# A change to a kernel

A Trainium2 kernel in raw Bass. Each change is traced through the code before it is run; then its result is given, and at the end why.

## The inputs

The reference program's inputs, by name, type and shape:

~~~text
x: float32 [3125, 128]
src: int32 [100000]
dst: int32 [100000]
edge_attr_16: float32 [100000, 16]
edge_attr_6: float32 [100000, 6]
L0_gnn_W: float32 [128, 128]
L0_gnn_a: float32 [4, 80]
L1_gnn_W_neigh: float32 [128, 128]
L1_gnn_b_neigh: float32 [128]
L1_gnn_W_self: float32 [128, 128]
L1_gnn_b_self: float32 [128]
L2_gnn_Wg: float32 [128, 128]
L2_gnn_Ws: float32 [128, 128]
L2_gnn_bg: float32 [128]
L2_gnn_W1: float32 [128, 512]
L2_gnn_b1: float32 [512]
L2_gnn_W2: float32 [512, 512]
L2_gnn_b2: float32 [512]
L2_gnn_W3: float32 [512, 128]
L2_gnn_b3: float32 [128]
L3_gnn_W: float32 [128, 128]
L3_gnn_b: float32 [128]
L3_gnn_We: float32 [6, 128]
L3_gnn_be: float32 [128]
~~~

## The kernel

This version passes the check below. Parts that the changes do not touch are left out, as marked.

~~~python
import concourse.bass as bass
from concourse import mybir
from contextlib import ExitStack
FP32 = mybir.dt.float32
BF16 = mybir.dt.bfloat16
FP16 = mybir.dt.float16
I32 = mybir.dt.int32
ALU = mybir.AluOpType
ACT = mybir.ActivationFunctionType
AX = mybir.AxisListType.X
ds = bass.ds
N = 3125
E = 100000
F = 128
# ... lines 15 to 18 left out
TS = 96
NT = -(-N // TS)
LAST = N - TS * (NT - 1)
NPAD = NT * TS
EP, EC = 125, 800
# ... lines 24 to 36 stand in the diff
E6C = 3 * EF3
OCOL = TS + E6C
HCOL = 64
FAR = 20000.0
# ... lines 41 to 47 left out
class Steps:
    def __init__(self, eng, sem):
        self.eng, self.sem, self.n, self.at = eng, sem, 0, 0
    def done(self, ins):
        ins.then_inc(self.sem, 1)
        self.n += 1
    def wait(self):
        self.eng.wait_ge(self.sem, self.at + self.n)
    def __call__(self, ins):
        self.done(ins)
        self.wait()
def gnn_stack(nc, x, src, dst, ea16, ea6, W0, a0, Wn, bn, Wsf, bs, Wg, Ws, bg, W1, b1, W2, b2, W3, b3, W4, b4, We, be, out):
    ctx = ExitStack()
    with ctx:
        def sb(name, shape, dt=FP32):
            return ctx.enter_context(nc.sbuf_tensor(name, shape, dt))
        def sem(name):
            return ctx.enter_context(nc.semaphore(name))
# ... lines 66 to 68 left out
        records = dram("records", [CH * NC, W])
        counts = dram("counts", [NT, TS, DW], FP16)
        arenaA = sb("arenaA", [128, NC * W])
        arenaB = sb("arenaB", [128, EC * W])
        arenaC = sb("arenaC", [128, 6 * EC + 500])
        ident = sb("ident", [128, 128])
        identb = sb("identb", [128, 128], BF16)
        ones = sb("ones", [128, 128])
# ... lines 77 to 85 stand in the diff
        xT, esum = arenaD[:, 0:NPAD], arenaD[:, NPAD:2 * NPAD]
        w0s = sb("w0s", [F, F])
        w0T = sb("w0T", [F, F])
        ablk = sb("ablk", [F, 2 * HEADS])
        edgeblk = sb("edgeblk", [128, 8 * HEADS])
        wcat = sb("wcat", [F, F + 2 * HEADS])
        wnT = sb("wnT", [F, F])
        wsT = sb("wsT", [F, F])
        wgs = sb("wgs", [F, 2, F])
        w4s = sb("w4s", [F, F])
        wext = sb("wext", [128, F])
        brow1 = sb("brow1", [2, F])
        brow3 = sb("brow3", [1, F])
# ... lines 99 to 107 stand in the diff
        smalls = sb("smalls", [128, 2, 48])
        ea16s = arenaA[0:EP, 0:EC * EF0]
        rec = arenaB[0:EP, :].rearrange("p (c w) -> p c w", w=W)
# ... lines 111 to 118 stand in the diff
        HE = EC // 2 * EF3
        ysflat = ys[:, :, :].rearrange("p t f -> p (t f)")
        e6h = [ysflat[0:EP, 0:HE], esum[0:EP, 0:HE]]
# ... lines 122 to 138 stand in the diff
        zerow = arenaC[:, 6 * EC - BANK:6 * EC]
        lut = arenaD[0:TS, 2 * NPAD - NC * 6:2 * NPAD].bitcast(BF16).rearrange("p (c h) -> p c h", h=12)
        o = 0
        stat = arenaC[:, o:o + UN * GR * 64].bitcast(BF16).rearrange("p (s f) -> p s f", f=128); o += UN * GR * 64
        statf = arenaC[:, o:o + UN * GR * TS].rearrange("p (s f) -> p s f", f=TS); o += UN * GR * TS
# ... lines 144 to 158 left out
        BW = BT * TS
# ... lines 160 to 163 left out
        acc = [ctx.enter_context(nc.psum_tensor(f"acc{b}", [128, BANK], FP32)) for b in range(8)]
        psT = acc[7][0:TS, 0:256].bitcast(BF16).rearrange("p (j e) -> p j e", j=GR)
        psS = acc[7][:, 256:256 + GR * HEADS * 3]
        ld_ends, ld_x, ld_e16, ld_e6, ld_w, ld_w2, ld_w3 = (
            sem(n) for n in ("ld_ends", "ld_x", "ld_e16", "ld_e6", "ld_w", "ld_w2", "ld_w3"))
        pool_step, pool_passed, consts, sent_done, e6_split = (sem(n) for n in ("pool_step", "pool_passed", "consts", "sent_done", "e6_split"))
        prep_in, prep_out = sem("prep_in"), sem("prep_out")
# ... lines 171 to 185 stand in the diff
        xh_ready, halves_ready, xT_in, xT_ready = (sem(n) for n in ("xh_ready", "halves_ready", "xT_in", "xT_ready"))
        tile_used, neigh_out, deg_in, deg_out = (sem(n) for n in ("tile_used", "neigh_out", "deg_in", "deg_out"))
        blk_ready, blk_used, out_done = sem("blk_ready"), sem("blk_used"), sem("out_done")
        mlp_in, mlp_out = sem("mlp_in"), sem("mlp_out")
        TURNS = NG // UN
        block = ctx.enter_context(nc.Block())
        @block.sync
        def _(sp):
            for lo, hi in ((0, 112), (112, EP)):
                sp.dma_start(srci[lo:hi, :], src.rearrange("(p c) -> p c", p=EP)[lo:hi, :]).then_inc(ld_ends, 16)
                sp.dma_start(dsti[lo:hi, :], dst.rearrange("(p c) -> p c", p=EP)[lo:hi, :]).then_inc(ld_ends, 16)
            sp.wait_ge(consts, 1)
            sp.dma_start(xs[0:TS, 0:NT - 1, :], x[0:TS * (NT - 1), :].rearrange("(t p) f -> p t f", p=TS)).then_inc(ld_x, 16)
            sp.dma_start(xs[0:LAST, NT - 1, :], x[TS * (NT - 1):N, :]).then_inc(ld_x, 16)
            sp.dma_start(w0s[:, :], W0).then_inc(ld_w, 16)
# ... lines 201 to 204 left out
            for j in range(8):
                sp.dma_start(edgeblk[EF0 * j:EF0 * j + EF0, HEADS * j:HEADS * j + HEADS],
                             a0[:, 2 * HF:2 * HF + EF0].rearrange("h d -> d h"), allow_slow_non_contiguous=True).then_inc(ld_w, 16)
            for lo, hi in ((0, 112), (112, EP)):
                sp.dma_start(ea16s[lo:hi, :], ea16.rearrange("(p c) d -> p (c d)", p=EP)[lo:hi, :]).then_inc(ld_e16, 16)
# ... lines 210 to 218 stand in the diff
                            (brow1[1:2, :], bs.rearrange("(a f) -> a f", a=1)),
                            (brow3[0:1, :], b3.rearrange("(a f) -> a f", a=1)),
                            (bcol[:, 0:1], bg.rearrange("(p a) -> p a", a=1)),
# ... lines 222 to 227 left out
                sp.dma_start(to, frm, allow_slow_non_contiguous=True).then_inc(ld_w2, 16)
            for k in range(TP):
                sp.wait_ge(piece_ready, k + 1)
                sp.dma_start(table[k * TT * TS:(k + 1) * TT * TS, :].rearrange("(t p) f -> p t f", p=TS),
                             tpiece).then_inc(piece_done, 16)
# ... lines 233 to 245 stand in the diff
                sp.dma_start(to, frm).then_inc(ld_w3, 16)
            for lay in range(3):
                if lay:
                    sp.wait_ge(tile_used, NT * lay)
                sp.dma_start(ring0, counts[0, :, :]).then_inc(count_in[AR], 16)
                for s in range(AR):
                    sp.dma_start(ring[:, s, :], counts[1 + s, :, :]).then_inc(count_in[s], 16)
                with sp.Fori(1, (NT - 1) // AR) as i:
                    for s in range(AR):
                        sp.wait_ge(tile_used, i * AR + (NT * lay + 2 + s - AR))
                        sp.dma_start(ring[:, s, :],
                                     counts[ds(i * AR + (1 + s), 1), :, :].rearrange("t p d -> p (t d)")).then_inc(count_in[s], 16)
            sp.wait_ge(x_ready, 4)
            sp.dma_start(out[0:TS * (NT - 1), :].rearrange("(t p) f -> p t f", p=TS), xs[0:TS, 0:NT - 1, :]).then_inc(out_done, 16)
            sp.dma_start(out[TS * (NT - 1):N, :], xs[0:LAST, NT - 1, :]).then_inc(out_done, 16)
            sp.wait_ge(out_done, 32)
        @block.gpsimd
        def _(pool):
# ... lines 264 to 270 left out
            nc.gpsimd.memset(zerob[:, :], 0.0).then_inc(consts, 1)
            step.done(nc.gpsimd.memset(ones[:, :], 1.0))
            step.done(nc.gpsimd.memset(ident[:, :], 0.0))
            step.done(nc.gpsimd.memset(degsel[:, :], 0.0))
            step(nc.gpsimd.memset(tril[:, :], 1.0))
            step.done(nc.gpsimd.affine_select(out=tril[:, :], in_=tril[:, :], compare_op=ALU.is_gt, fill=0.0,
# ... lines 277 to 288 stand in the diff
            pool.sem_inc(consts, 1)
            pool.wait_ge(ld_e6, 64)
            for k in range(2):
                e = e6h[k].rearrange("p (c d) -> p c d", d=EF3)
                to = recb[:, k * (EC // 2):(k + 1) * (EC // 2), :]
                for part in range(3):
                    at = 2 * R_E6 + EF3 * part
# ... lines 296 to 311 stand in the diff
                    pool.sem_inc(pool_passed, 1)
                    for s in range(HALF):
# ... lines 314 to 325 stand in the diff
                c0 = i * SLOTS + k * GR
                step(nc.gpsimd.tensor_copy(
                    rowid[:, k * GR:(k + 1) * GR],
                    recs[:, ds(c0, GR), R_DST:R_DST + 1].rearrange("p c w -> p (c w)").bitcast(I32)))
                pool.sem_inc(pool_passed, 1)
# ... lines 331 to 336 left out
            with pool.Fori(1, TURNS) as i:
                step.at = i * UN - UN
                for k in range(UN):
                    pool.wait_ge(msg_ready, i * UN + (k + 1 - UN))
                    gather(i, k)
        @block.tensor
        def _(pe):
            pe.wait_ge(consts, 2)
            pe.wait_ge(ld_w, 16 * (1 + 2 * HEADS + 8))
            nc.tensor.transpose(acc[0][:, 0:F], w0s[:, :], ident[:, :]).then_inc(prep_in, 1)
# ... lines 347 to 349 left out
            nc.tensor.transpose(acc[2][:, 0:F], wnT[:, :], ident[:, :]).then_inc(prep_in, 1)
            nc.tensor.transpose(acc[3][:, 0:F], wsT[:, :], ident[:, :]).then_inc(prep_in, 1)
            pe.wait_ge(prep_out, 4)
            pe.wait_ge(ld_x, 32)
            def turn_x(q, first):
                if q == 8:
                    pe.wait_ge(xT_ready, first + 1)
# ... lines 357 to 362 left out
            for t in range(NT):
                if t >= 4:
                    pe.wait_ge(prep_out, 4 + t - 3)
# ... lines 366 to 373 stand in the diff
                    last = nc.tensor.transpose(acc[5][:, k * EP:(k + 1) * EP], ein[:, k * 128:(k + 1) * 128], ident[0:EP, 0:EP])
                last.then_inc(eT_in, 1)
                pe.wait_ge(eT_out, i + 1)
                for k in range(4):
                    last = nc.tensor.matmul(acc[6][0:EP, k * 32:(k + 1) * 32], eT[:, k * EP:(k + 1) * EP], edgeblk[:, :],
# ... lines 379 to 382 left out
            pe.wait_ge(lut_in, 1)
# ... lines 384 to 386 left out
            last.then_inc(lut_pe, 1)
            pe.wait_ge(lut_act, 1)
            for k in range(24):
                if k >= 4:
                    pe.wait_ge(lut_act, k - 2)
                nc.tensor.matmul(acc[k % 4][0:TS, 0:NC // 2], s3T[:, k // 2, :], inTile[:, (k % 2) * (NC // 2):(k % 2 + 1) * (NC // 2)],
                                 start=True, stop=True).then_inc(lut_pe, 1)
            pe.wait_ge(lut_act, 25)
            pe.wait_ge(el_out, EC // 32)
            pe.wait_ge(prep_out, 4 + NT)
            pe.wait_ge(offs_read, 1)
            pe.wait_ge(zero_ready, 1)
            for b in range(7):
                last = nc.tensor.matmul(acc[b][:, :], zerob[:, :], zerow[:, :].bitcast(BF16)[:, 0:BANK], start=True, stop=False, skip_group_check=True)
            def turn_stat(i, k):
                pe.wait_ge(stat_ready, i * UN + k + 1)
                if not (isinstance(i, int) and i * UN + k == 0):
                    pe.wait_ge(looked, i * UN + k)
                for j in range(GR):
                    last = nc.tensor.transpose(psT[:, j, :], stat[:, (k % UN) * GR + j, 0:TS], identb[:, :])
                last.then_inc(turned, 1)
            def look_up(i, k):
                pe.wait_ge(dT_ready, i * UN + k + 1)
                for j in range(GR):
                    c = (i * UN + k) * GR + j
# ... lines 412 to 439 stand in the diff
            turn(0)
            with pe.Fori(1, TURNS - 1) as i:
                turn(i)
            turn(TURNS - 1, last=True)
            for lay in range(3):
# ... lines 445 to 458 left out
                def count_tile(k, tile, start):
                    for h, half in enumerate((xh, xl)):
                        for b, (at, n) in enumerate(DB):
                            last = nc.tensor.matmul(acc[b][:, 0:n], half[:, ds(k, 1), :].rearrange("p t f -> p (t f)"),
                                                    tile[:, at:at + n], start=start and h == 0, stop=False,
                                                    skip_group_check=True)
# ... lines 465 to 472 left out
                for q in range(NB):
                    tiles = range(q * BT, min(NT, q * BT + BT))
                    n = len(tiles) * TS
                    cols = slice(q * BW, q * BW + n)
                    if lay == 1:
                        at = 9 * q
# ... lines 479 to 515 left out
        def _(act):
# ... lines 517 to 530 left out
            for t in range(NT):
# ... lines 532 to 537 left out
                nc.scalar.copy(ssrc[:, t, :], acc[t % 4][0:TS, TW:TW + HEADS]).then_inc(prep_out, 1)
            act.wait_ge(ld_e16, 32)
            def edge_logits(i):
                nc.scalar.copy(ein[:, :], ea16s[:, ds(i * 512, 512)]).then_inc(ein_ready, 1)
                act.wait_ge(eT_in, i + 1)
                nc.scalar.copy(eT[:, :], acc[5][:, 0:4 * EP]).then_inc(eT_out, 1)
                act.wait_ge(el_in, i + 1)
                nc.scalar.copy(rec[:, ds(i * 32, 32), R_EA:R_EA + HEADS],
                               acc[6][0:EP, 0:128].rearrange("p (c h) -> p c h", h=HEADS)).then_inc(el_out, 1)
# ... lines 547 to 551 left out
            def copy_stat(i, k):
                act.wait_ge(turned, i * UN + k + 1)
                s = (k % UN) * GR
                nc.scalar.copy(dT[:, s:s + GR, :], psT[:, :, :]).then_inc(dT_ready, 1)
# ... lines 556 to 584 stand in the diff
                        copy_stat(i, k + 2)
# ... lines 586 to 593 stand in the diff
            last.then_inc(lut_act, 1)
            for k in range(24):
                act.wait_ge(lut_pe, k + 2)
                last = nc.scalar.copy(lut[:, (k % 2) * (NC // 2):(k % 2 + 1) * (NC // 2), k // 2], acc[k % 4][0:TS, 0:NC // 2])
# ... lines 598 to 606 stand in the diff
            turn(0)
            with act.Fori(1, TURNS - 1) as i:
                turn(i)
            turn(TURNS - 1, last=True)
            act.wait_ge(main_done, NC)
# ... lines 612 to 616 left out
            for lay in range(4):
# ... lines 618 to 625 left out
                if lay != 1:
                    act.wait_ge(tile_used, NT * (lay + 1))
                    for b, (at, n) in enumerate(DB):
                        nc.scalar.mul(neT[:, at:at + n], acc[b][:, 0:n], 1.0 / XS).then_inc(neigh_out, 1)
                else:
                    for q in range(NB):
                        n = min(NPAD - q * BW, BW)
                        at = 9 * q
                        act.wait_ge(mlp_in, at + 1)
                        nc.scalar.activation(h0[:, 0:n], acc[7][:, 0:n], ACT.Relu, bias=bcol[:, 0:1]).then_inc(mlp_out, 1)
                        for m in range(KH):
                            act.wait_ge(mlp_in, at + 2 + m)
                            nc.scalar.activation(h1[:, m, 0:n], acc[m][:, 0:n], ACT.Tanh, bias=bcol[:, 1 + m:2 + m]).then_inc(mlp_out, 1)
                        for m in range(KH):
                            act.wait_ge(mlp_in, at + 6 + m)
                            nc.scalar.activation(h2[:, m, 0:n], acc[4 + m][:, 0:n], ACT.Tanh, bias=bcol[:, 1 + KH + m:2 + KH + m]).then_inc(mlp_out, 1)
        @block.vector
        def _(dve):
            step = Steps(dve, dve_step)
# ... lines 645 to 687 stand in the diff
                if part < 2:
                    step(V.tensor_tensor(ssrc[:, :, :], ssrc[:, :, :], s3[:, :, :, part], ALU.subtract))
            step(V.memset(mf[0:1, 0, :], 0.0))
# ... lines 691 to 713 stand in the diff
            dve.wait_ge(maps_ready, 1)
            dve.wait_ge(consts, 3)
            dve.wait_ge(recs_in, 16)
            V.memset(zerow[:, :], 0.0).then_inc(zero_ready, 1)
            def stat_group(i, k):
# ... lines 719 to 728 stand in the diff
                z = smalls[:, k % 2, 0:16]
                z3 = z.rearrange("p (j h) -> p j h", h=HEADS)
                dve.wait_ge(src_logits, i * UN + k + 1)
                V.tensor_reduce(z, psS[:, :].rearrange("p (a b) -> p a b", b=3), AX, ALU.add).then_inc(looked, 1)
# ... lines 733 to 741 left out
                V.tensor_tensor(z3, z3, m.rearrange("p (j a) -> p j a", a=1).to_broadcast([128, GR, HEADS]), ALU.subtract).then_inc(shifted, 1)
            def messages(i, k):
# ... lines 744 to 751 left out
                if not (isinstance(i, int) and i * UN + k < 2):
                    dve.wait_ge(main_done, (i * UN + k) * GR - GR)
# ... lines 754 to 757 left out
            def one_hot(i, k, j):
# ... lines 759 to 761 left out
                V.tensor_scalar(hot[j], iotad[:, :], recs[:, ds(c, 1), R_DC:R_DC + 1].rearrange("p c w -> p (c w)"),
                                None, ALU.is_equal).then_inc(hot_ready, 1)
# ... lines 764 to 781 left out
            before = step.n
            with dve.Fori(1, TURNS - 1) as i:
                step.at = i * PER_TURN - PER_TURN
                turn(i)
                assert step.n == before + PER_TURN
# ... lines 787 to 793 stand in the diff
            V.tensor_scalar(scr, yr, 0.0, None, ALU.min).then_inc(elu_in, 1)
            dve.wait_ge(elu_in, 1)
            step(V.scalar_tensor_tensor(yr, yr, 0.0, xr, ALU.max, ALU.add))
            dve.wait_ge(elu_exp, 1)
            step(V.scalar_tensor_tensor(yr, scr, -1.0, yr, ALU.add, ALU.add))
            def wide(v):
                return v.rearrange("p (t a) -> p t a", a=1).to_broadcast([TS, NT, F])
            def norm():
# ... lines 802 to 806 left out
                V.tensor_scalar(st[0:TS, 0, :], st[0:TS, 0, :], 1.0 / F, EPS, ALU.mult, ALU.add).then_inc(root_in, 1)
            for lay in range(4):
# ... lines 809 to 811 left out
                V.tensor_tensor(xr, xr, wide(st[0:TS, 2, :]), ALU.mult).then_inc(x_ready, 1)
# ... lines 813 to 816 left out
                V.scalar_tensor_tensor(xl, xr, XS, xh, ALU.mult, ALU.subtract).then_inc(halves_ready, 1)
# ... lines 818 to 858 left out
~~~

## The check

Each version is built for the chip and then run in the instruction-level simulator with its race detector on. The run must end, and the outputs must be finite and agree with the reference within bounds. A version can fail by a data race, a semaphore race, a deadlock, NaN or inf, wrong values, a read of memory that it has not written, or a refusal by the build. The simulator fills memory that was never written with NaN and refuses most reads of bytes that still belong to an earlier tile. The race detector takes semaphore waits and drains, with what follows from them, as order. Queue order serves between TensorE's matmuls and transposes, except in the row-tile case below; on another engine it does not order a compute instruction's write after an earlier compute instruction's read, whatever the distance. It also counts as data races, when nothing orders them, two engines on one PSUM bank and 32-partition quadrant, reads included; two matmuls from different row tiles of one tiling mode into one bank and quadrant; and two Pool instructions in which different Q7 cores both read or both write the same 16 partitions, the cores being counted from each operand's start partition. A wait on an engine's compute instruction covers its earlier compute instructions. Most reads of SBUF or PSUM bytes last written under another tensor's name are refused, padding included.

## Change 1, to the kernel above

~~~diff
--- before.py
+++ after.py
@@ -24,13 +24,17 @@
 CH = 128
 GR = 4
 UN = 4
-NC = -(-(E // CH + NT) // (GR * UN)) * GR * UN
+NBIN = 2 * NT
+NC = -(-(E // CH + NBIN) // (GR * UN)) * GR * UN
 NG = NC // GR
 SLOTS = GR * UN
 BANK = 512
 DW = 3136
 DB = [(b * BANK, min(BANK, DW - b * BANK)) for b in range(-(-DW // BANK))]
-CEN = 1562
+HB = 3
+LOW = HB * BANK
+HW_ = DW - LOW
+BLOCKS = [64, 96, 160, 240, 240]
 W = 16
 R_DST, R_DC, R_SL, R_EA, R_E6 = 0, 1, 2, 3, 7
 TW = F + HEADS
@@ -77,9 +81,9 @@
         zerob = sb("zerob", [128, 128], BF16)
         tril = sb("tril", [128, 128])
         degsel = sb("degsel", [128, F])
-        iotad = sb("iotad", [128, DW], FP16)
+        iotad = sb("iotad", [128, HW_], FP16)
         iotas = sb("iotas", [128, TS], BF16)
-        binid = sb("binid", [128, NT])
+        binid = sb("binid", [128, NBIN])
         xs = sb("xs", [128, NT, F])
         ys = sb("ys", [128, NT, F])
         arenaD = sb("arenaD", [128, 2 * NPAD])
@@ -99,9 +103,10 @@
         bcol = sb("bcol", [F, 1 + 2 * KH])
         ssrc = sb("ssrc", [TS, NT, HEADS])
         s3 = sb("s3", [TS, NT, HEADS, 3], BF16)
-        bins = sb("bins", [128, 8, NT])
-        binsi = sb("binsi", [128, NT], I32)
-        tmap = sb("tmap", [1, 3, NC + 1], I32)
+        bins = sb("bins", [128, 6, NBIN])
+        carry = sb("carry", [EP, NBIN])
+        binsi = sb("binsi", [128, NBIN], I32)
+        tmap = sb("tmap", [1, 2, NC + 1], I32)
         st = sb("st", [128, 3, NT])
         places = sb("places", [EP, 2, SLOTS], I32)
         rowid = sb("rowid", [128, SLOTS], I32)
@@ -111,8 +116,14 @@
         recb = arenaB[0:EP, :].bitcast(BF16).rearrange("p (c w) -> p c w", w=2 * W)
         parts = [arenaC[0:EP, k * EC:(k + 1) * EC] for k in range(6)]
         srci, dsti = parts[0].bitcast(I32), parts[1].bitcast(I32)
-        mask, cum, srcf, tidf, pos, zero = parts
-        posi, parti = parts[5].bitcast(I32), parts[1].bitcast(I32)
+        srcf, half, tidf, work, pos = parts[0], parts[1], parts[2], parts[3], parts[4]
+        posi = parts[5].bitcast(I32)
+        MB = max(BLOCKS)
+        binb = parts[0][:, 0:EC // 2].bitcast(BF16)
+        masks = [parts[0][:, EC // 2 + k * MB // 2:EC // 2 + (k + 1) * MB // 2] for k in range(2)]
+        cums = [parts[1][:, k * MB:(k + 1) * MB] for k in range(2)]
+        zero = parts[2][:, 0:MB]
+        whole = [parts[2][:, (k + 1) * MB:(k + 2) * MB].bitcast(I32) for k in range(2)]
         eT = arenaC[:, 6 * EC:6 * EC + 4 * EP]
         ein = xT[0:EP, 0:512]
         batch = xT[0:EP, 512:512 + 2 * SLOTS * W].rearrange("p (h s w) -> p h s w", h=2, s=SLOTS)
@@ -122,17 +133,20 @@
         TP = 3
         TT = NT // TP
         tpiece = ysflat[0:TS, HE:HE + TT * TW].rearrange("p (t w) -> p t w", w=TW)
-        SP_ = 24
-        sent = esum[:, HE:HE + NC // SP_ * W].rearrange("p (c w) -> p c w", w=W)
+        SC = (NPAD - HE) // W
+        PADS = -(-NC // SC)
+        sent = esum[:, HE:HE + SC * W].rearrange("p (c w) -> p c w", w=W)
         mf = arenaC[0:NT, 0:3 * (NC + 1)].rearrange("p (k c) -> p k c", k=3)
         s3T = arenaC[0:NT, 3 * (NC + 1):3 * (NC + 1) + 6 * TS].bitcast(BF16).rearrange("p (k s) -> p k s", k=12)
+        assert 3 * (NC + 1) + 6 * TS <= 5 * EC
         inTile = arenaC[0:NT, 6 * EC:6 * EC + NC // 2].bitcast(BF16)
         endc = bins[0:NT, 0, 0:2]
+        beside = bins[0:NT, 1, 0:NT]
         recs = arenaA[:, :].rearrange("p (c w) -> p c w", w=W)
         recsb = arenaA[:, :].bitcast(BF16).rearrange("p (c w) -> p c w", w=2 * W)
-        hot = [arenaB[:, s * DW // 2:(s + 1) * DW // 2].bitcast(FP16) for s in range(GR)]
-        o = GR * DW // 2
-        stage = arenaB[0:TS, o:o + DW].bitcast(FP16); o += DW
+        hot = [arenaB[:, s * HW_ // 2:(s + 1) * HW_ // 2].bitcast(FP16) for s in range(GR)]
+        o = GR * HW_ // 2
+        stage = arenaB[0:TS, o:o + DW // 2].bitcast(FP16); o += DW // 2
         msg = arenaB[:, o:o + 2 * GR * F].rearrange("p (s f) -> p s f", f=F); o += 2 * GR * F
         gt = arenaB[:, o:o + SLOTS * TW].rearrange("p (s w) -> p s w", w=TW); o += SLOTS * TW
         assert o <= EC * W
@@ -171,15 +185,17 @@
         piece_ready, piece_done = sem("piece_ready"), sem("piece_done")
         ein_ready, eT_in, eT_out, el_in, el_out = (sem(n) for n in ("ein_ready", "eT_in", "eT_out", "el_in", "el_out"))
         dve_step, act_step, act_passed = sem("dve_step"), sem("act_step"), sem("act_passed")
-        totals_ready, prefix_in, rank_done = (sem(n) for n in ("totals_ready", "prefix_in", "rank_done"))
+        totals_ready, prefix_in = (sem(n) for n in ("totals_ready", "prefix_in"))
         maps_ready, recs_in = sem("maps_ready"), sem("recs_in")
         scattered = [sem(f"scattered{h}") for h in range(2)]
         gathered = [sem(f"gathered{s}") for s in range(SLOTS)]
         stat_ready, statf_ready, turned, dT_ready = (sem(n) for n in ("stat_ready", "statf_ready", "turned", "dT_ready"))
         src_logits, looked, shifted, exped, msg_ready = (sem(n) for n in ("src_logits", "looked", "shifted", "exped", "msg_ready"))
-        hot_ready, main_done, evac_done, stage_free, stored = (
-            sem(n) for n in ("hot_ready", "main_done", "evac_done", "stage_free", "stored"))
-        lut_in, lut_pe, lut_act, banks_free = (sem(n) for n in ("lut_in", "lut_pe", "lut_act", "banks_free"))
+        hot_ready, main_done, copied, six_out, six_zero, released = (
+            sem(n) for n in ("hot_ready", "main_done", "copied", "six_out", "six_zero", "released"))
+        half_out, half_stored, half_free = ([sem(f"{n}{h}") for h in ("low", "high")] for n in ("out_", "stored_", "free_"))
+        ranked = sem("ranked")
+        lut_in, lut_pe, lut_act = (sem(n) for n in ("lut_in", "lut_pe", "lut_act"))
         offs_read, zero_ready, chunk_ids, esum_ready = (sem(n) for n in ("offs_read", "zero_ready", "chunk_ids", "esum_ready"))
         count_in = [sem(f"count_in{s}") for s in range(AR + 1)]
         elu_in, elu_exp, root_in, root_out, x_ready = (sem(n) for n in ("elu_in", "elu_exp", "root_in", "root_out", "x_ready"))
@@ -210,9 +226,10 @@
                 for k in range(2):
                     sp.dma_start(e6h[k][lo:hi, :],
                                  ea6.rearrange("(p c) d -> p (c d)", p=EP)[lo:hi, k * HE:(k + 1) * HE]).then_inc(ld_e6, 16)
-            for k in range(SP_):
-                sp.dma_start(records.rearrange("(p c) w -> p c w", c=NC)[:, k * (NC // SP_):(k + 1) * (NC // SP_), :],
-                             sent).then_inc(sent_done, 16)
+            for k in range(PADS):
+                n = min(SC, NC - k * SC)
+                sp.dma_start(records.rearrange("(p c) w -> p c w", c=NC)[:, k * SC:k * SC + n, :],
+                             sent[:, 0:n, :]).then_inc(sent_done, 16)
             for to, frm in ((wnT[:, :], Wn), (wsT[:, :], Wsf),
                             (wgs[:, 0, :], Wg), (wgs[:, 1, :], Ws), (w4s[:, :], W4),
                             (brow1[0:1, :], bn.rearrange("(a f) -> a f", a=1)),
@@ -233,13 +250,14 @@
             for h in range(2):
                 sp.wait_ge(scattered[h], 8 * EC)
             sp.dma_start(arenaA[:, :], records.rearrange("(p c) w -> p (c w)", c=NC)).then_inc(recs_in, 16)
-            sp.sem_inc(stage_free, 2)
+            for h in range(2):
+                sp.sem_inc(half_free[h], 1)
             with sp.Fori(0, NT) as t:
-                sp.wait_ge(evac_done, t + 1)
-                sp.dma_start(counts[ds(t, 1), :, :].rearrange("t p d -> p (t d)"),
-                             stage[:, ds((t % 2) * DW, DW)]).then_inc(stored, 16)
-                sp.wait_ge(stored, t * 16 + 16)
-                sp.sem_inc(stage_free, 1)
+                for h, (lo, hi) in enumerate(((0, LOW), (LOW, DW))):
+                    sp.wait_ge(half_out[h], t + 1)
+                    sp.dma_start(counts[ds(t, 1), :, lo:hi].rearrange("t p d -> p (t d)"), stage[:, lo:hi]).then_inc(half_stored[h], 16)
+                    sp.wait_ge(half_stored[h], t * 16 + 16)
+                    sp.sem_inc(half_free[h], 1)
             sp.wait_ge(main_done, NC)
             sp.wait_ge(msg_ready, NG)
             for to, frm in ((w1s, W1), (w2s, W2.rearrange("(k p) n -> p k n", p=F)), (w3s, W3.rearrange("(k p) n -> p k n", p=F))):
@@ -277,12 +295,12 @@
                                               base=0, pattern=[[1, 128]], channel_multiplier=-1))
             step.done(nc.gpsimd.affine_select(out=degsel[:, :], in_=degsel[:, :], compare_op=ALU.not_equal, fill=1.0,
                                               base=-OCOL, pattern=[[0, F]], channel_multiplier=1))
-            step.done(nc.gpsimd.iota(binid[:, :], pattern=[[1, NT]], base=0, channel_multiplier=0,
+            step.done(nc.gpsimd.iota(binid[:, :], pattern=[[1, NBIN]], base=0, channel_multiplier=0,
                                      allow_small_or_imprecise_dtypes=True))
             step(nc.gpsimd.affine_select(out=ident[:, :], in_=ident[:, :], compare_op=ALU.not_equal, fill=1.0,
                                          base=0, pattern=[[-1, 128]], channel_multiplier=1))
             nc.gpsimd.tensor_copy(identb[:, :], ident[:, :]).then_inc(consts, 1)
-            step.done(nc.gpsimd.iota(iotad[:, :], pattern=[[1, DW]], base=-CEN, channel_multiplier=0,
+            step.done(nc.gpsimd.iota(iotad[:, :], pattern=[[1, HW_]], base=0, channel_multiplier=0,
                                      allow_small_or_imprecise_dtypes=True))
             step(nc.gpsimd.iota(iotas[:, :], pattern=[[1, TS]], base=0, channel_multiplier=0,
                                      allow_small_or_imprecise_dtypes=True))
@@ -296,16 +314,12 @@
                     step(nc.gpsimd.tensor_copy(to[:, :, at:at + EF3], e))
                     if part < 2:
                         step(nc.gpsimd.tensor_tensor(e, e, to[:, :, at:at + EF3], ALU.subtract))
-            pool.wait_ge(sent_done, 16 * SP_)
-            pool.wait_ge(rank_done, 1)
-            nc.gpsimd.iota(mf[:, 1, :], pattern=[[1, NC + 1]], base=0, channel_multiplier=0,
-                           allow_small_or_imprecise_dtypes=True).then_inc(chunk_ids, 1)
-            pool.wait_ge(el_out, EC // 32)
+            pool.wait_ge(sent_done, 16 * PADS)
             HALF = SLOTS
             def scatter(i):
                 for h in range(2):
                     c0 = i * (2 * HALF) + h * HALF
-                    if not isinstance(i, int):
+                    if not (isinstance(i, int) and i == 0):
                         pool.wait_ge(scattered[h], i * (16 * HALF))
                     step.done(nc.gpsimd.tensor_copy(places[:, h, :], posi[:, ds(c0, HALF)]))
                     step(nc.gpsimd.tensor_copy(batch[:, h, :, :], rec[:, ds(c0, HALF), :]))
@@ -314,12 +328,25 @@
                         nc.gpsimd.indirect_dma_start(
                             out=records, out_offset=bass.IndirectOffsetOnAxis(ap=places[:, h, s:s + 1], axis=0),
                             in_=batch[:, h, s, :], in_offset=None).then_inc(scattered[h], 16)
-            scatter(0)
-            with pool.Fori(1, EC // (2 * HALF)) as i:
-                step.at = i * 4 - 4
-                scatter(i)
-            step.n += 2 * (EC // HALF) - 8
+            start = 0
+            before = step.n
+            for blk, cols in enumerate(BLOCKS):
+                pool.wait_ge(ranked, blk + 1)
+                pool.wait_ge(el_out, (start + cols) // 32)
+                if start + cols == EC:
+                    nc.gpsimd.iota(mf[:, 1, :], pattern=[[1, NC + 1]], base=0, channel_multiplier=0,
+                                   allow_small_or_imprecise_dtypes=True).then_inc(chunk_ids, 1)
+                first, end = start // (2 * HALF), (start + cols) // (2 * HALF)
+                if blk == 0:
+                    scatter(0)
+                    first = 1
+                step.n = before + 4
+                with pool.Fori(first, end) as i:
+                    step.at = i * 4 - 4
+                    scatter(i)
+                start += cols
             step.at = 0
+            step.n = before + 2 * (EC // HALF)
             pool.wait_ge(recs_in, 16)
             pool.wait_ge(piece_done, 16 * TP)
             def gather(i, k):
@@ -366,8 +393,8 @@
                 nc.tensor.matmul(acc[t % 4][0:TS, 0:F + 2 * HEADS], xT[:, t * TS:(t + 1) * TS], wcat[:, :],
                                  start=True, stop=True).then_inc(prep_in, 1)
             pe.wait_ge(totals_ready, 1)
-            nc.tensor.matmul(acc[4][0:EP, 0:NT], tril[0:EP, 0:EP], bins[0:EP, 0, :], start=True, stop=True)
-            nc.tensor.matmul(acc[4][:, 64:64 + NT], ones[0:EP, :], bins[0:EP, 0, :], start=True, stop=True).then_inc(prefix_in, 1)
+            nc.tensor.matmul(acc[4][0:EP, 0:NBIN], tril[0:EP, 0:EP], bins[0:EP, 0, :], start=True, stop=True)
+            nc.tensor.matmul(acc[4][:, 128:128 + NBIN], ones[0:EP, :], bins[0:EP, 0, :], start=True, stop=True).then_inc(prefix_in, 1)
             def edge_logits(i):
                 pe.wait_ge(ein_ready, i + 1)
                 for k in range(4):
@@ -412,28 +439,42 @@
                     last = nc.tensor.matmul(psS[:, j * 12:(j + 1) * 12], dT[:, (k % UN) * GR + j, :],
                                             lut[:, ds(c, 1), :].rearrange("p c h -> p (c h)"), start=True, stop=True)
                 last.then_inc(src_logits, 1)
-            def main(i, k, chunks):
-                pe.wait_ge(msg_ready, i * UN + k + 1)
-                pe.wait_ge(statf_ready, i * UN + k + 1)
-                for j in chunks:
-                    c = (i * UN + k) * GR + j
-                    s = (k % UN) * GR + j
-                    pe.wait_ge(banks_free, c + 1)
-                    pe.wait_ge(hot_ready, c + 1)
-                    for b, (at, n) in enumerate(DB):
-                        nc.tensor.matmul(acc[b][:, 0:n], stat[:, s, :], hot[j][:, at:at + n], start=False, stop=False,
-                                         skip_group_check=True)
-                    nc.tensor.matmul(acc[6][0:TS, HCOL:HCOL + F], statf[:, s, :], msg[:, (k % 2) * GR + j, :],
-                                     start=False, stop=False, skip_group_check=True).then_inc(main_done, 1)
+            def products(i, k, j, high):
+                s = (k % UN) * GR + j
+                pe.wait_ge(hot_ready, (i * UN + k) * GR + (j + 1))
+                for b, (at, n) in enumerate(DB[HB:] if high else DB[:HB]):
+                    nc.tensor.matmul(acc[b + HB * high][:, 0:n], stat[:, s, :], hot[j][:, b * BANK:b * BANK + n],
+                                     start=False, stop=False, skip_group_check=True)
+                nc.tensor.matmul(acc[6][0:TS, HCOL:HCOL + F], statf[:, s, :], msg[:, (k % 2) * GR + j, :],
+                                 start=False, stop=False, skip_group_check=True).then_inc(main_done, 1)
+            def group(i, k, ahead, chunk):
+                for j in range(GR):
+                    chunk(j)
+                    if ahead and j == 0:
+                        turn_stat(i, k + 2)
+                    if ahead and j == 1:
+                        look_up(i, k + 2)
             def turn(i, last=False):
                 for k in range(UN):
-                    main(i, k, (0,))
-                    if not (last and k + 2 >= UN):
-                        turn_stat(i, k + 2)
-                    main(i, k, (1,))
-                    if not (last and k + 2 >= UN):
-                        look_up(i, k + 2)
-                    main(i, k, (2, 3))
+                    ahead = not (last and k + 2 >= UN)
+                    pe.wait_ge(msg_ready, i * UN + k + 1)
+                    pe.wait_ge(statf_ready, i * UN + k + 1)
+                    code = pe.value_load(tmap[0:1, 1, ds(i * UN + k, 1)], min_val=0, max_val=NBIN + 1)
+                    with pe.If(code == 0):
+                        def chunk(j):
+                            own = pe.value_load(tmap[0:1, 0, ds((i * UN + k) * GR + j, 1)], min_val=1, max_val=NBIN + 1)
+                            pe.wait_ge(released, own)
+                            with pe.If(own % 2 == 1):
+                                products(i, k, j, 0)
+                            with pe.Else():
+                                products(i, k, j, 1)
+                        group(i, k, ahead, chunk)
+                    with pe.Else():
+                        pe.wait_ge(released, code)
+                        with pe.If(code % 2 == 1):
+                            group(i, k, ahead, lambda j: products(i, k, j, 0))
+                        with pe.Else():
+                            group(i, k, ahead, lambda j: products(i, k, j, 1))
             for k in range(2):
                 turn_stat(0, k)
                 look_up(0, k)
@@ -556,29 +597,43 @@
                 if not (isinstance(i, int) and i * UN + k < UN):
                     act.wait_ge(main_done, (i * UN + k) * GR - (UN - 1) * GR)
                 nc.scalar.copy(statf[:, s:s + GR, :], stat[:, s:s + GR, 0:TS]).then_inc(statf_ready, 1)
+            def evacuate(code, high):
+                banks = list(enumerate(DB))[HB:2 * HB] if high else list(enumerate(DB))[:HB]
+                for b, (at, n) in banks:
+                    last = nc.scalar.copy(stage[:, at:at + n], acc[b][0:TS, 0:n])
+                last.then_inc(copied, 1)
+                act.wait_ge(copied, code)
+                for b, (at, n) in banks:
+                    last = nc.scalar.copy(acc[b][0:TS, 0:n], zerow[0:TS, 0:n])
+                last.then_inc(half_out[high], 1)
             def check_chunk(i, k, j):
                 c = (i * UN + k) * GR + j
-                ends = act.value_load(tmap[0:1, 1, ds(c, 1)], min_val=0, max_val=1)
-                with act.If(ends != 0):
-                    tile = act.value_load(tmap[0:1, 0, ds(c, 1)], min_val=0, max_val=NT - 1)
+                now = act.value_load(tmap[0:1, 0, ds(c, 1)], min_val=1, max_val=NBIN + 1)
+                then = act.value_load(tmap[0:1, 0, ds(c + 1, 1)], min_val=1, max_val=NBIN + 1)
+                with act.If(now != then):
+                    code = act.value_load(tmap[0:1, 0, ds(c, 1)], min_val=1, max_val=NBIN)
+                    order = (code + 1) // 2
                     act.wait_ge(main_done, c + 1)
-                    act.wait_ge(stage_free, tile + 1)
-                    for b, (at, n) in enumerate(DB):
-                        nc.scalar.copy(stage[:, ds((tile % 2) * DW + at, n)], acc[b][0:TS, 0:n])
-                    nc.scalar.copy(ys[0:TS, ds(tile, 1), :].rearrange("p t f -> p (t f)"), acc[6][0:TS, HCOL:HCOL + F]).then_inc(act_step, 1)
-                    act.wait_ge(act_step, tile + 1)
-                    for b in range(7):
-                        n = BANK if b < 6 else HCOL + F
-                        last = nc.scalar.copy(acc[b][0:TS, 0:n], zerow[0:TS, 0:n])
-                    last.then_inc(evac_done, 1)
-                    act.wait_ge(evac_done, tile + 1)
-                    act.sem_inc(act_passed, 1)
-                act.sem_inc(banks_free, 1)
+                    with act.If(now % 2 == 1):
+                        act.wait_ge(half_free[0], order)
+                        evacuate(code, 0)
+                    with act.Else():
+                        act.wait_ge(half_free[1], order)
+                        nc.scalar.copy(stage[:, 2 * LOW:DW], acc[6][0:TS, 0:DW - 2 * LOW])
+                        nc.scalar.copy(ys[0:TS, ds(order - 1, 1), :].rearrange("p t f -> p (t f)"), acc[6][0:TS, HCOL:HCOL + F]).then_inc(six_out, 1)
+                        act.wait_ge(six_out, order)
+                        nc.scalar.copy(acc[6][0:TS, 0:HCOL + F], zerow[0:TS, 0:HCOL + F]).then_inc(six_zero, 1)
+                        act.wait_ge(six_zero, order)
+                        act.wait_ge(half_out[0], order)
+                        act.sem_inc(released, 1)
+                        evacuate(code, 1)
+                        act.wait_ge(half_out[1], order)
+                        act.sem_inc(released, 1)
             def turn(i, last=False):
                 for k in range(UN):
                     if not (last and k + 1 >= UN):
                         exp_group(i, k + 1)
-                    ending = act.value_load(tmap[0:1, 2, ds(i * UN + k, 1)], min_val=0, max_val=GR)
+                    ending = act.value_load(tmap[0:1, 1, ds(i * UN + k + NG, 1)], min_val=0, max_val=GR)
                     with act.If(ending != 0):
                         check_chunk(i, k, 0)
                     if not (last and k + 2 >= UN):
@@ -586,8 +641,6 @@
                     with act.If(ending != 0):
                         for j in range(1, GR):
                             check_chunk(i, k, j)
-                    with act.If(ending == 0):
-                        act.sem_inc(banks_free, GR)
             act.wait_ge(lut_pe, 1)
             for k in range(2):
                 last = nc.scalar.copy(s3T[:, k * 6:k * 6 + 6, :], acc[k][0:NT, :].bitcast(BF16)[:, 0:6 * TS].rearrange("p (k s) -> p k s", k=6))
@@ -598,9 +651,7 @@
                 last.then_inc(lut_act, 1)
             act.wait_ge(lut_act, 25)
             act.sem_inc(lut_in, 1)
-            act.wait_ge(maps_ready, 1)
-            act.wait_ge(zero_ready, 1)
-            act.sem_inc(banks_free, 1)
+            act.sem_inc(released, 2)
             copy_stat(0, 0)
             exp_group(0, 0)
             copy_stat(0, 1)
@@ -645,43 +696,66 @@
             V = nc.vector
             dve.wait_ge(ld_ends, 64)
             step.done(V.tensor_copy(rec[:, :, R_DST].bitcast(I32), dsti))
-            step.done(V.tensor_scalar(rec[:, :, R_DC], dsti, float(-CEN), None, ALU.add))
-            step.done(V.tensor_copy(srcf, srci))
-            step(V.tensor_scalar(pos.bitcast(I32), srci, 5, None, ALU.logical_shift_right))
-            step(V.tensor_scalar(tidf, pos.bitcast(I32), 1.0 / 3, -1.0 / 3, ALU.mult, ALU.add))
+            step.done(V.tensor_copy(work, srci))
+            step.done(V.tensor_scalar(pos, dsti, float(LOW), -float(LOW), ALU.is_ge, ALU.mult))
+            step(V.tensor_scalar(posi, srci, 5, None, ALU.logical_shift_right))
+            step.done(V.tensor_tensor(rec[:, :, R_DC], pos, dsti, ALU.add))
+            step(V.tensor_scalar(tidf, posi, 1.0 / 3, -1.0 / 3, ALU.mult, ALU.add))
             step(V.tensor_scalar(tidf, tidf, RNE, None, ALU.add))
             step(V.tensor_scalar(tidf, tidf, -RNE, None, ALU.add))
-            step(V.scalar_tensor_tensor(rec[:, :, R_SL], tidf, float(-TS), srcf, ALU.mult, ALU.add))
+            step(V.scalar_tensor_tensor(rec[:, :, R_SL], tidf, float(-TS), work, ALU.mult, ALU.add))
+            step.done(V.tensor_scalar(half, pos, -1023.0 / LOW, 1.0, ALU.mult, ALU.add))
+            step(V.tensor_scalar(work, pos, -0.5 / LOW, None, ALU.mult))
+            step.done(V.tensor_tensor(work, work, tidf, ALU.add))
+            dve.wait_ge(consts, 2)
+            step.wait()
+            for t in range(NT):
+                step(V.scalar_tensor_tensor(pos, tidf, binid[0:EP, t:t + 1], half, ALU.is_equal, ALU.mult,
+                                            accum_out=bins[0:EP, 1, t:t + 1]))
+            step(V.tensor_copy(binsi[0:EP, 0:NT], bins[0:EP, 1, 0:NT]))
+            step.done(V.tensor_scalar(binsi[0:EP, NT:NBIN], binsi[0:EP, 0:NT], 10, None, ALU.logical_shift_right))
+            step.done(V.tensor_scalar(binb, work, 2.0, None, ALU.mult))
+            step(V.tensor_scalar(binsi[0:EP, 0:NT], binsi[0:EP, 0:NT], 1023, None, ALU.bitwise_and))
             step.done(V.memset(zero, 0.0))
-            step(V.memset(pos, 0.0))
-            dve.wait_ge(consts, 2)
-            for b in range(NT):
-                step(V.tensor_scalar(mask, tidf, binid[0:EP, b:b + 1], 0.0, ALU.is_equal, ALU.add, accum_out=bins[0:EP, 0, b:b + 1]))
-            V.tensor_copy(bins[0:EP, 1, :], bins[0:EP, 0, :]).then_inc(totals_ready, 1)
+            V.tensor_copy(bins[0:EP, 0, :].rearrange("p (t h) -> p h t", h=2),
+                          binsi[0:EP, :].rearrange("p (h t) -> p h t", h=2)).then_inc(totals_ready, 1)
+            dve.wait_ge(totals_ready, 1)
+            step.wait()
             dve.wait_ge(prefix_in, 1)
-            step(V.tensor_scalar(bins[:, 2, :], acc[4][:, 64:64 + NT], float(CH - 1), None, ALU.add))
+            step(V.tensor_scalar(bins[:, 2, :], acc[4][:, 128:128 + NBIN], float(CH - 1), None, ALU.add))
             step(V.tensor_copy(binsi[:, :], bins[:, 2, :]))
             step(V.tensor_scalar(binsi[:, :], binsi[:, :], 7, None, ALU.logical_shift_right))
+            step.done(V.memset(bins[:, 5, :], 0.0))
             step(V.tensor_copy(bins[:, 3, :], binsi[:, :]))
             step(V.tensor_scalar(bins[:, 3, :], bins[:, 3, :], 1.0, None, ALU.max))
-            step(V.memset(bins[:, 5, :], 0.0))
             step(V.tensor_tensor_scan(bins[:, 4, :], bins[:, 3, :], bins[:, 5, :], 0.0, ALU.add, ALU.add))
-            step(V.tensor_tensor(bins[:, 6, :], bins[:, 4, :], bins[:, 3, :], ALU.subtract))
-            step(V.tensor_scalar(bins[:, 6, :], bins[:, 6, :], float(CH), -1.0, ALU.mult, ALU.add))
-            V.tensor_tensor(bins[0:EP, 7, :], bins[0:EP, 6, :], acc[4][0:EP, 0:NT], ALU.add).then_inc(offs_read, 1)
+            step(V.tensor_tensor(bins[:, 2, :], bins[:, 4, :], bins[:, 3, :], ALU.subtract))
+            step(V.tensor_scalar(bins[:, 2, :], bins[:, 2, :], float(CH), -1.0, ALU.mult, ALU.add))
+            V.tensor_tensor(carry[:, :], bins[0:EP, 2, :], acc[4][0:EP, 0:NBIN], ALU.add).then_inc(offs_read, 1)
             dve.wait_ge(offs_read, 1)
-            for b in range(NT):
-                step(V.tensor_scalar(mask, tidf, binid[0:EP, b:b + 1], None, ALU.is_equal))
-                step(V.tensor_tensor_scan(cum, mask, zero, bins[0:EP, 7, b:b + 1], ALU.add, ALU.add))
-                step(V.tensor_tensor(cum, cum, mask, ALU.mult))
-                step(V.tensor_tensor(pos, pos, cum, ALU.add))
-            step(V.tensor_copy(posi, pos))
-            step.done(V.tensor_scalar(parti, posi, CH - 1, None, ALU.bitwise_and))
-            step(V.tensor_scalar(mask.bitcast(I32), posi, 7, None, ALU.logical_shift_right))
-            step(V.tensor_copy(srcf, mask.bitcast(I32)))
-            step(V.tensor_copy(tidf, parti))
-            step(V.scalar_tensor_tensor(pos, tidf, float(NC), srcf, ALU.mult, ALU.add))
-            V.tensor_copy(posi, pos).then_inc(rank_done, 1)
+            start = 0
+            for cols in BLOCKS:
+                at = slice(start, start + cols)
+                for b in range(0, NBIN, 2):
+                    for u in range(2):
+                        step.done(V.tensor_scalar(masks[u].bitcast(BF16)[:, 0:cols], binb[:, at], binid[0:EP, b + u:b + u + 1], None, ALU.is_equal))
+                    step.wait()
+                    for u in range(2):
+                        step.done(V.tensor_tensor_scan(cums[u][:, 0:cols], masks[u].bitcast(BF16)[:, 0:cols], zero[:, 0:cols],
+                                                       carry[:, b + u:b + u + 1], ALU.add, ALU.add))
+                    step.wait()
+                    for u in range(2):
+                        step.done(V.tensor_copy(carry[:, b + u:b + u + 1], cums[u][:, cols - 1:cols]))
+                        step(V.copy_predicated(pos[:, at], masks[u].bitcast(mybir.dt.int16)[:, 0:cols], cums[u][:, 0:cols]))
+                step(V.tensor_copy(posi[:, at], pos[:, at]))
+                step.done(V.tensor_scalar(whole[0][:, 0:cols], posi[:, at], CH - 1, None, ALU.bitwise_and))
+                step(V.tensor_scalar(whole[1][:, 0:cols], posi[:, at], 7, None, ALU.logical_shift_right))
+                step.done(V.tensor_copy(cums[0][:, 0:cols], whole[0][:, 0:cols]))
+                step(V.tensor_copy(cums[1][:, 0:cols], whole[1][:, 0:cols]))
+                step(V.scalar_tensor_tensor(pos[:, at], cums[0][:, 0:cols], float(NC), cums[1][:, 0:cols], ALU.mult, ALU.add))
+                V.tensor_copy(posi[:, at], pos[:, at]).then_inc(ranked, 1)
+                start += cols
+            dve.wait_ge(ranked, len(BLOCKS))
             dve.wait_ge(prep_out, 4 + NT)
             for part in range(3):
                 step(V.tensor_copy(s3[:, :, :, part], ssrc[:, :, :]))
@@ -691,23 +765,24 @@
             dve.wait_ge(chunk_ids, 1)
             for k in range(2):
                 if k:
-                    step(V.tensor_copy(bins[:, 5, :], bins[:, 4, :]))
-                    step(V.memset(bins[:, 5, NT - 1:NT], FAR))
+                    step(V.tensor_copy(beside, bins[0:NT, 4, 1:NBIN:2]))
+                    step(V.memset(beside[:, NT - 1:NT], FAR))
                 else:
-                    step(V.tensor_tensor(bins[:, 5, :], bins[:, 4, :], bins[:, 3, :], ALU.subtract))
-                step(V.tensor_tensor(bins[0:NT, 6, :], bins[0:NT, 5, :], ident[0:NT, 0:NT], ALU.mult))
-                step(V.tensor_reduce(endc[:, k:k + 1], bins[0:NT, 6, :], AX, ALU.add))
+                    step(V.tensor_tensor(beside, bins[0:NT, 4, 0:NBIN:2], bins[0:NT, 3, 0:NBIN:2], ALU.subtract))
+                step(V.tensor_tensor(bins[0:NT, 2, 0:NT], beside, ident[0:NT, 0:NT], ALU.mult))
+                step(V.tensor_reduce(endc[:, k:k + 1], bins[0:NT, 2, 0:NT], AX, ALU.add))
             step(V.tensor_scalar(mf[:, 2, 0:NC], mf[:, 1, 0:NC], endc[:, 0:1], None, ALU.is_ge))
             dve.wait_ge(el_out, EC // 32)
             V.scalar_tensor_tensor(inTile, mf[:, 1, 0:NC], endc[:, 1:2], mf[:, 2, 0:NC], ALU.is_lt, ALU.mult).then_inc(lut_in, 1)
-            for b in range(NT):
+            for b in range(NBIN):
                 step(V.scalar_tensor_tensor(mf[0:1, 0, :], mf[0:1, 1, :], bins[0:1, 4, b:b + 1], mf[0:1, 0, :], ALU.is_ge, ALU.add))
-            m = mf[0:1, 0, :]
-            step.done(V.tensor_scalar(tmap[:, 0, 0:NC], m[:, 0:NC], float(NT - 1), None, ALU.min))
-            step.done(V.tensor_tensor(tmap[:, 1, 0:NC], m[:, 1:NC + 1], m[:, 0:NC], ALU.subtract))
-            m4 = m[:, 0:NC].rearrange("p (g j) -> p g j", j=GR)
-            e4 = m[:, 1:NC + 1].rearrange("p (g j) -> p g j", j=GR)
-            step(V.tensor_tensor(tmap[:, 2, 0:NG].rearrange("p (g j) -> p g j", j=1), e4[:, :, GR - 1:GR], m4[:, :, 0:1], ALU.subtract))
+            step.done(V.tensor_scalar(tmap[:, 0, :], mf[0:1, 0, :], 1.0, None, ALU.add))
+            m4 = mf[0:1, 0, 0:NC].rearrange("p (g j) -> p g j", j=GR)
+            e4 = mf[0:1, 0, 1:NC + 1].rearrange("p (g j) -> p g j", j=GR)
+            one = mf[0:1, 2, 0:NG].rearrange("p (g j) -> p g j", j=1)
+            step.done(V.tensor_tensor(tmap[:, 1, NG:2 * NG].rearrange("p (g j) -> p g j", j=1), e4[:, :, GR - 1:GR], m4[:, :, 0:1], ALU.subtract))
+            step(V.tensor_tensor(one, m4[:, :, GR - 1:GR], m4[:, :, 0:1], ALU.is_equal))
+            step(V.scalar_tensor_tensor(tmap[:, 1, 0:NG].rearrange("p (g j) -> p g j", j=1), m4[:, :, 0:1], 1.0, one, ALU.add, ALU.mult))
             dve.wait_ge(lut_in, 2)
             step(V.memset(stat[:, :, :], 0.0))
             V.memset(stat[:, :, OCOL:OCOL + 2], 1.0).then_inc(maps_ready, 1)
@@ -719,10 +794,9 @@
                 s = (k % UN) * GR
                 if not (isinstance(i, int) and i * UN + k < UN):
                     dve.wait_ge(main_done, (i * UN + k) * GR - (UN - 1) * GR)
-                for j in range(GR):
-                    c = (i * UN + k) * GR + j
-                    V.tensor_scalar(stat[:, s + j, 0:TS], iotas[:, :], recs[:, ds(c, 1), R_SL:R_SL + 1].rearrange("p c w -> p (c w)"),
-                                    None, ALU.is_equal)
+                V.tensor_tensor(stat[:, s:s + GR, 0:TS],
+                                iotas[:, :].rearrange("p (a f) -> p a f", a=1).to_broadcast([128, GR, TS]),
+                                recs[:, ds((i * UN + k) * GR, GR), R_SL:R_SL + 1].to_broadcast([128, GR, TS]), ALU.is_equal)
                 V.tensor_copy(stat[:, s:s + GR, TS:OCOL],
                               recsb[:, ds((i * UN + k) * GR, GR), 2 * R_E6:2 * R_E6 + E6C]).then_inc(stat_ready, 1)
             def logits(i, k):
@@ -787,7 +861,8 @@
             step.at = 0
             step.n = before + PER_TURN * (TURNS - 2)
             turn(TURNS - 1, last=True)
-            dve.wait_ge(evac_done, NT)
+            for h in range(2):
+                dve.wait_ge(half_out[h], NT)
             dve.wait_ge(esum_ready, 1)
             step.done(V.memset(neT[:, DW:NPAD], 0.0))
             V.memset(esum[:, DW:NPAD], 0.0).then_inc(esum_ready, 1)
~~~

### Trace

1. Hunks in order.
- Constants: `NBIN` = 66, `NC` 816 to 848, `NG` 212, `TURNS` 53, `LOW` 1536, `HW_` 1600, `BLOCKS`.
- Buffers: `iotad`, `binid`, `bins`, `carry`, `binsi`, `tmap`.
- `arenaC` views: `binb`, `masks`, `cums`, `zero`, `whole`. `sent`, `hot` and `stage` are resized.
- Semaphores: `rank_done`, `evac_done`, `stage_free`, `stored` and `banks_free` go. `ranked`, `copied`, `six_*`, `released` and the per-half triples arrive.
- Sync: padding DMAs and two stores per tile.
- Pool: iotas and scatter by block.
- PE: prefix products and one half of the banks per chunk, chosen by `tmap`.
- ACT: evacuation per half.
- DVE: packed histogram, two-way ranking by block, maps, a broadcast compare, and final waits.

2. Sizes. NT = 33, so 781 + 66 = 847 rounds up to 848. `DB[:3]` covers 0 to 1535. `DB[3:]` gives offsets 0, 512, 1024, 1536 with a last n of 64, so 1600 = `HW_`. `BLOCKS` sums to 800. SBUF per partition: `arenaA` +2048 B, `iotad` -3072, `bins` +528, `carry` +264, `binsi` and `binid` +132 each, `tmap` 2451 to 1698 words = -3012. The total shrinks by 2980 B, so space closes.

3. Arithmetic of the split. `pos` is 0 or -1536. 1023/1536 = 341/512 exactly, so `half` is 1 or 1024. `work` is 0 or 0.5 plus the tile, since the fp32 product rounds to 0.5. `binb` holds 0 to 65, exact in BF16. A partition has 800 edges, so the packed sum is at most 819200, below 2^24, and the low count stays below 1024. `iotad` reaches 1599, exact in FP16. The interleave `(t h)` against `(h t)` agrees. Values close.

4. Start of the DVE stream, looking for reuse without a wait. `work` (parts[3]) takes `srci`, `pos` takes the comparison of `dsti`, and the `step` on `posi` waits for all three. `half` lies on parts[1], where `dsti` was last read by `step.done(V.tensor_tensor(rec[:, :, R_DC], pos, dsti, ALU.add))`. Several `step(...)` waits come after that read and before `half` is written. `work` is rewritten after the `step` on `R_SL`. `pos` is rewritten in the histogram loop after `step.wait()`. These close.

5. After the histogram the instructions are:
 a. `step(V.tensor_copy(binsi[0:EP, 0:NT], bins[0:EP, 1, 0:NT]))`, waited.
 b. `step.done(V.tensor_scalar(binsi[0:EP, NT:NBIN], binsi[0:EP, 0:NT], 10, None, ALU.logical_shift_right))`, which reads columns 0 to 32 and only increments.
 c. `step.done(V.tensor_scalar(binb, work, 2.0, None, ALU.mult))`, which only increments.
 d. `step(V.tensor_scalar(binsi[0:EP, 0:NT], binsi[0:EP, 0:NT], 1023, None, ALU.bitwise_and))`, which writes columns 0 to 32.
Does anything order the write of d after the read of b? `done` is `ins.then_inc(self.sem, 1)` and `self.n += 1`, with no wait. The wait inside `step(...)` at d follows d. The last wait before d belongs to a and covers only a and what preceded it. No drain and no other engine stands between. Bytes 0 to 131 of `binsi` on partitions 0 to 124 are read by b and written by d. Under the check, Vector queue order does not order a write after an earlier read, whatever the distance, so c in between gives nothing. This pair is unordered on every schedule.

6. The following lines. `memset(zero)` lands on parts[2], where `tidf` was last read in the waited loop. `bins[0:EP, 0]` reads `binsi` after the wait of d. `totals_ready` and `step.wait()` precede the later rewrite of `binsi[:, :]`. Closed.

7. Ranking. Masks sit at parts[0] words 400 to 639, clear of `binb` at 0 to 399. Per pair, both masks are waited, then both scans. Each carry copy is followed by a predicated copy with a wait, so `cums` and `carry` are free when rewritten. At block end `whole` is written, waited, read and waited. `posi[:, at]` is rewritten after its readers were waited. Each block uses its own columns of `pos`. This closes.

8. Pool scatter. Blocks end at columns 64, 160, 320, 560, 800, and divided by 32 that gives trips 0-1, 2-4, 5-9, 10-16, 17-24. In the loop `step.at + step.n` on entry is before + 4i, matching four steps per trip. `scattered[h]` at i*256 equals 16 DMAs times 16 per trip. Row 1 of `mf` (words 849 to 1697) is written after `ranked` 5, past every reader of parts 1 and 2. `mf` and `s3T` end at 3123, below parts[5], so `posi` survives during scatter.

9. `one` writes `mf[0:1, 2, ...]`, which the `inTile` instruction read without a `step`. Is that the same fault as in step 5? No. The 66 `step` waits of the loop over `NBIN` follow it, and a wait on a later instruction of the engine covers earlier ones. Closed by that loop.

10. PE and ACT protocol. Codes are 2t+1 for low and 2t+2 for high. `released` starts at 2, so tile 0 runs both halves. Tile 1 low needs 3, given after bank 6 is cleared and `half_out[0]` reached 1. Tile 1 high needs 4, given after banks 3 to 5 are cleared. Tail chunks carry 67, and `released` ends at 68. `copied` reaches `code` because evacuations come in code order, so reads of banks precede the clears. Bank 6 is read, `six_out` waited, then cleared. `half_free[h]` reaches t+1 after t stores. The order chunk 0, `turn_stat`, chunk 1, `look_up` matches ACT's check 0, `copy_stat`, checks 1 to 3. No cycle appears.

11. Other overlaps. `lut` begins at word 1248 of `arenaD`, above `batch`, which ends at 1024. It covers `sent`, but `chunk_ids` follows the wait `16 * PADS` and `lut_in` follows `chunk_ids`. `acc[4][:, 128:194]` stays in one bank. The new `stat` compare has inputs starting at partition 0, so the two-quadrant hang in the Trainium skill's VectorE page does not arise.

12. Weighing. Steps 2 to 4 and 6 to 11 close. Step 5 leaves a read by the shift and a write by the mask on the same `binsi` columns with no wait between. It comes early, on every schedule, and needs no particular data. The values would likely come out right in queue order, so the forecast is that the race detector stops the run with a data race on `binsi`.

Verdict before the run: it fails with a data race (chance of passing: 8 in 100).

### Result

The version passed the check.

## Why change 1 passed

A near version produced NaN or inf:

~~~text
NonfiniteError: records has 16384 nan elements, 0.9433962264150944%
~~~

From that version to this one:

~~~diff
--- before.py
+++ after.py
@@ -134,6 +134,7 @@
         TT = NT // TP
         tpiece = ysflat[0:TS, HE:HE + TT * TW].rearrange("p (t w) -> p t w", w=TW)
-        SP_ = 24
-        sent = esum[:, HE:HE + NC // SP_ * W].rearrange("p (c w) -> p c w", w=W)
+        SC = (NPAD - HE) // W
+        PADS = -(-NC // SC)
+        sent = esum[:, HE:HE + SC * W].rearrange("p (c w) -> p c w", w=W)
         mf = arenaC[0:NT, 0:3 * (NC + 1)].rearrange("p (k c) -> p k c", k=3)
         s3T = arenaC[0:NT, 3 * (NC + 1):3 * (NC + 1) + 6 * TS].bitcast(BF16).rearrange("p (k s) -> p k s", k=12)
@@ -226,7 +227,8 @@
                     sp.dma_start(e6h[k][lo:hi, :],
                                  ea6.rearrange("(p c) d -> p (c d)", p=EP)[lo:hi, k * HE:(k + 1) * HE]).then_inc(ld_e6, 16)
-            for k in range(SP_):
-                sp.dma_start(records.rearrange("(p c) w -> p c w", c=NC)[:, k * (NC // SP_):(k + 1) * (NC // SP_), :],
-                             sent).then_inc(sent_done, 16)
+            for k in range(PADS):
+                n = min(SC, NC - k * SC)
+                sp.dma_start(records.rearrange("(p c) w -> p c w", c=NC)[:, k * SC:k * SC + n, :],
+                             sent[:, 0:n, :]).then_inc(sent_done, 16)
             for to, frm in ((wnT[:, :], Wn), (wsT[:, :], Wsf),
                             (wgs[:, 0, :], Wg), (wgs[:, 1, :], Ws), (w4s[:, :], W4),
@@ -313,5 +315,5 @@
                     if part < 2:
                         step(nc.gpsimd.tensor_tensor(e, e, to[:, :, at:at + EF3], ALU.subtract))
-            pool.wait_ge(sent_done, 16 * SP_)
+            pool.wait_ge(sent_done, 16 * PADS)
             HALF = SLOTS
             def scatter(i):
@@ -640,4 +642,15 @@
                         for j in range(1, GR):
                             check_chunk(i, k, j)
+            act.wait_ge(lut_pe, 1)
+            for k in range(2):
+                last = nc.scalar.copy(s3T[:, k * 6:k * 6 + 6, :], acc[k][0:NT, :].bitcast(BF16)[:, 0:6 * TS].rearrange("p (k s) -> p k s", k=6))
+            last.then_inc(lut_act, 1)
+            for k in range(24):
+                act.wait_ge(lut_pe, k + 2)
+                last = nc.scalar.copy(lut[:, (k % 2) * (NC // 2):(k % 2 + 1) * (NC // 2), k // 2], acc[k % 4][0:TS, 0:NC // 2])
+                last.then_inc(lut_act, 1)
+            act.wait_ge(lut_act, 25)
+            act.sem_inc(lut_in, 1)
+            act.sem_inc(released, 2)
             copy_stat(0, 0)
             exp_group(0, 0)
~~~

Raising `NC` from 816 to 848 breaks an old divisibility. `records` has 128 × 848 rows of 16 words. Rows that receive no edge hold only what the padding DMAs write, and `sp.dma_start(arenaA[:, :], records.rearrange(...))` reads every row.

The near version kept `SP_ = 24` and `NC // SP_`. 816 / 24 is exactly 34, but 848 // 24 is 35, and 24 × 35 = 840. The last 8 columns of each partition were never padded. That is 128 × 8 × 16 = 16384 elements of 1736704, or 0.9434 %: exactly the count and percentage in the message. No scattered record filled them.

The passing version uses `PADS = -(-NC // SC)` and `n = min(SC, NC - k * SC)`. With `NPAD` 3168 and `HE` 2400 (six values per edge, as the name `ea6` suggests, and three BF16 parts of six fill words 7 to 15 of `W = 16`), `SC` is 48 and `PADS` 18: seventeen full pieces cover 816 columns and the last covers 32. `pool.wait_ge(sent_done, 16 * PADS)` holds the scatters until all have landed. The printed difference also adds the ACT copies into `s3T` and `lut`, with their increments of `lut_act`, `lut_in` and `released`. Those lines write nothing to `records`, so they do not bear on the reported NaN, but PE waits on `lut_act` and could not have finished without them. The deciding rule is the checker's: memory never written holds NaN. The fault would not be confined to the checker, since stale DRAM would enter the unused slots; its effect on a chip is not run.

The trace in hindsight. No step visited the coverage of the padding DMAs. Step 2 computed 848 yet never divided it by the old 24 pieces. Step 11 used `16 * PADS` only as an ordering point and did not count the columns written. `NC // SP_` in the removed lines and `min(SC, NC - k * SC)` in the added ones would have shown the risk.

Step 5 carried the forecast. It is right that no printed wait stands between the shift's read of `binsi[0:EP, 0:NT]` and the in-place `bitwise_and`; `step.done` only increments. By the stated checker rule that pair should be reported, yet the run passed. The output does not explain the disagreement, so its "on every schedule" certainty about a report, which step 12 repeats as the forecast, was false. The passing version still has the pair, and the pass does not settle it for a chip. The Trainium skill describes a drain after Vector operations but says an instruction that is not held starts earlier. The sizes in step 2 recount correctly.

To carry over. When a change alters a count that a fixed number of DMAs divides up to initialise a buffer, multiply pieces by piece size and compare with the full extent that is later read, remainder included.
